# A change to a kernel

A Trainium2 kernel in raw Bass. Each change is traced through the code before it is run; then its result is given, and at the end why.

## The inputs

From the reference program:

~~~python
kernel_name = 'mk_macaron_d1_jaxref_r8_5b4eb3'
~~~

The reference program's inputs, by name, type and shape:

~~~text
L0_attn_u: float32 [8, 512, 128]
L0_attn_W_in: float32 [296, 128]
L0_attn_conv_w: float32 [160, 1, 4]
L0_attn_conv_b: float32 [160]
L0_attn_dt_bias: float32 [8]
L0_attn_A_log: float32 [8]
L0_attn_Dskip: float32 [8]
L0_attn_ln_w: float32 [256]
L0_attn_ln_b: float32 [256]
L0_attn_W_out: float32 [128, 256]
L0_ffn_router_w: float32 [128, 8]
L0_ffn_router_b: float32 [8]
L0_ffn_routed_w1: float32 [8, 128, 64]
L0_ffn_routed_w3: float32 [8, 128, 64]
L0_ffn_routed_w2: float32 [8, 64, 128]
L0_ffn_shared_w1: float32 [2, 128, 64]
L0_ffn_shared_w3: float32 [2, 128, 64]
L0_ffn_shared_w2: float32 [2, 64, 128]
~~~

## The kernel

This version passes the check below. Parts that the changes do not touch are left out, as marked.

~~~python
import concourse.bass as bass
from concourse import mybir
from contextlib import ExitStack
F32 = mybir.dt.float32
F32R = mybir.dt.float32r
BF16 = mybir.dt.bfloat16
ALU = mybir.AluOpType
ACT = mybir.ActivationFunctionType
AX = mybir.AxisListType
P = 128
B, L, D = 8, 512, 128
SEQ_TILES = L // P
TILES = B * SEQ_TILES
E, H, SHARED, TOP = 8, 64, 2, 2
PAIRS = (E + SHARED) // 2
EPS = 1e-5
HEADS, HDIM, STATE, TAPS = 8, 16, 16, 4
CHUNK = 32
BLOCKS = P // CHUNK
CHUNKS = L // CHUNK
HALF = HEADS * HDIM
HGROUPS = HEADS // BLOCKS
GATE_STEP = P // TOP
ARTANH = [1.0 / (2 * k + 1) for k in range(8)]
class Own:
    def __init__(self, engine, sem, base, most):
        self.engine, self.sem, self.base, self.most, self.n = engine, sem, base, most, 0
    def mark(self, instruction):
        self.n += 1
        instruction.then_inc(self.sem, 1)
    def ready(self):
        if self.n:
            self.engine.wait_ge(self.sem, self.base + self.n)
    def link(self, instruction):
        self.mark(instruction)
        self.ready()
    def close(self):
        assert self.n == self.most, self.n
def settle(engine, sem):
    engine.sem_inc(sem, 1)
def split_mm(pe, out, w_hi, w_lo, x_hi, x_lo, start, stop):
    pe.matmul(out, w_hi, x_hi, start=start, stop=False)
    pe.matmul(out, w_hi, x_lo, start=False, stop=False)
    return pe.matmul(out, w_lo, x_hi, start=False, stop=stop)
def run_steps(engine, step):
    step(0, 0, True, False)
    with engine.Fori(0, B // 2 - 1) as k:
        step(k * 2 + 1, 1, False, False)
        step(k * 2 + 2, 0, False, False)
    step(B - 1, 1, False, True)
class Norm:
    def __init__(self, nc, R, ctx, tag):
        def sb(name, shape):
            return [ctx.enter_context(nc.sbuf_tensor(f"{tag}_{name}{p}", shape, F32)) for p in range(2)]
        self.X, self.mhalf, self.settled = R["X"], R["mhalf"], R["settled"]
# ... lines 56 to 61 stand in the diff
        for p in range(2):
            dve.memset(self.mv[p][:, :, 2], EPS)
    def x(self, s, t):
        return self.X[:, bass.ds(s * SEQ_TILES + t, 1), :]
    def stats(self, dve, s):
        for t in range(SEQ_TILES):
            i = dve.bn_stats(self.stats_of[:, t, :], self.x(s, t))
        i.then_inc(self.own, 1)
    def moments(self, dve, s, p, tiles=range(SEQ_TILES)):
        for t in tiles:
            if t == 0:
                dve.wait_ge(self.own, s * 2 + 1)
                settle(dve, self.settled)
            i = dve.bn_aggr(self.mv[p][:, t, 0:2], self.stats_of[:, t, :])
            if t == SEQ_TILES - 1:
                i.then_inc(self.own, 1)
    def variance(self, dve, s, p):
        dve.wait_ge(self.own, s * 2 + 2)
        dve.tensor_reduce(self.ve[p][:, :], self.mv[p][:, :, 1:3], AX.X, ALU.add).then_inc(self.ve_ready, 1)
# ... lines 81 to 102 stand in the diff
    return a.rearrange("p (o e) -> p o e", o=1).to_broadcast([P, SEQ_TILES, E])
class Gates:
    OPS = 18
    def __init__(self, routing, dve, s, p, bank):
        self.r, self.dve, self.s, self.p, self.bank = routing, dve, s, p, bank
        self.own = Own(dve, routing.gate_own, s * self.OPS, self.OPS)
    def chain(self, instruction_of):
        self.own.ready()
        self.own.mark(instruction_of())
    def logits(self):
        self.dve.wait_ge(self.r.logits_ready, self.s + 1)
        v = self.bank[:, 0:SEQ_TILES * 2 * E].rearrange("p (t k e) -> p t k e", k=2, e=E)
        self.chain(lambda: self.dve.tensor_tensor(self.r.biased[:, :, :], v[:, :, 0, :], over_tiles(self.r.R["router_b"][:, :]), ALU.add))
        self.chain(lambda: self.dve.tensor_tensor(self.r.lg[0][:, :, :], v[:, :, 1, :], self.r.biased[:, :, :], ALU.add))
    def largest(self, k):
        self.chain(lambda: self.dve.tensor_reduce(self.r.top[:, k, :], self.r.lg[k][:, :, :], AX.X, ALU.max))
    def equal(self, k):
        self.chain(lambda: self.dve.tensor_tensor(self.r.eq[:, :, :], self.r.lg[k][:, :, :], over_experts(self.r.top[:, k, :]), ALU.is_equal))
    def order(self):
        self.chain(lambda: self.dve.tensor_tensor(self.r.key[:, :, :], self.r.eq[:, :, :], over_tiles(self.r.R["order"]), ALU.mult))
    def first_of(self):
        self.chain(lambda: self.dve.tensor_reduce(self.r.km[:, :], self.r.key[:, :, :], AX.X, ALU.max))
    def mark(self, k):
        self.chain(lambda: self.dve.tensor_tensor(self.r.one[:, :, k, :], self.r.key[:, :, :], over_experts(self.r.km[:, :]), ALU.is_equal))
    def remove(self):
        self.chain(lambda: self.dve.scalar_tensor_tensor(self.r.lg[1][:, :, :], self.r.one[:, :, 0, :], -3.0e38, self.r.lg[0][:, :, :],
                                                    ALU.mult, ALU.add))
    def distance(self):
        self.own.ready()
        self.dve.tensor_tensor(self.r.dm[:, :], self.r.top[:, 1, :], self.r.top[:, 0, :], ALU.subtract).then_inc(self.r.dm_ready, 1)
    def denominator(self):
        self.dve.wait_ge(self.r.ed_ready, self.s + 1)
        self.chain(lambda: self.dve.tensor_reduce(self.r.den[:, :], self.r.ed[:, :, :], AX.X, ALU.add))
    def weights(self):
        self.chain(lambda: self.dve.reciprocal(self.r.gk[:, :, 0], self.r.den[:, :]))
        self.chain(lambda: self.dve.tensor_tensor(self.r.gk[:, :, 1], self.r.ed[:, :, 0], self.r.gk[:, :, 0], ALU.mult))
    def parts(self):
        self.chain(lambda: self.dve.tensor_copy(self.r.gparts[:, :, :, 0], self.r.gk[:, :, :]))
        self.chain(lambda: self.dve.tensor_tensor(self.r.gparts[:, :, :, 1], self.r.gk[:, :, :], self.r.gparts[:, :, :, 0], ALU.subtract))
    def place(self):
        self.own.ready()
        N = SEQ_TILES * TOP
        self.dve.tensor_tensor(self.r.spots[self.p][:, :, :].rearrange("p t (k w e) -> p (t k) w e", k=TOP, e=E)[:, :, 0:2, :],
                          self.r.one[:, :, :, :].rearrange("p t k (o e) -> p (t k) o e", o=1).to_broadcast([P, N, 2, E]),
                          self.r.gparts[:, :, :, :].rearrange("p t k (w o) -> p (t k) w o", o=1).to_broadcast([P, N, 2, E]),
                          ALU.mult).then_inc(self.r.spots_ready, 1)
        self.own.close()
class Routing:
    def __init__(self, nc, R, ctx, tag, norm):
        def sb(name, shape, dt=F32):
            return ctx.enter_context(nc.sbuf_tensor(f"{tag}_{name}", shape, dt))
        self.R, self.norm = R, norm
        self.xh = [sb(f"xh{p}", [P, L], F32R) for p in range(2)]
        self.xl = [sb(f"xl{p}", [P, L], F32R) for p in range(2)]
        self.biased, self.eq = sb("biased", [P, SEQ_TILES, E]), sb("eq", [P, SEQ_TILES, E])
        self.key = sb("key", [P, SEQ_TILES, E])
        self.lg = [sb(f"lg{k}", [P, SEQ_TILES, E]) for k in range(TOP)]
        self.one = sb("one", [P, SEQ_TILES, TOP, E])
        self.top, self.km = sb("top", [P, TOP, SEQ_TILES]), sb("km", [P, SEQ_TILES])
        self.dm, self.ed, self.den = sb("dm", [P, SEQ_TILES]), sb("ed", [P, SEQ_TILES, 2]), sb("den", [P, SEQ_TILES])
        self.gk = sb("gk", [P, SEQ_TILES, TOP])
        self.gparts = sb("gparts", [P, SEQ_TILES, TOP, 2], F32R)
        self.spots = R["spots"]
# ... lines 166 to 170 left out
    def x_turn(self, pe, s, p, bank):
        pe.wait_ge(self.norm.xn_ready, s + 1)
        for t in range(SEQ_TILES):
            i = pe.transpose(bank[:, t * P:(t + 1) * P], self.norm.xn[p][:, t, :], self.R["ident"])
# ... lines 175 to 192 left out
def ffn_phase(nc, tag, R, norm, routing, next_norm, loading, weights, signals, out_dram, constant_columns=()):
    X, ident = R["X"], R["ident"]
    with ExitStack() as ctx:
        def sb(name, shape, dt=F32):
            return ctx.enter_context(nc.sbuf_tensor(f"{tag}_{name}", shape, dt))
# ... lines 198 to 240 left out
        def _(pool):
# ... lines 242 to 247 left out
            if loading:
                pool.wait_ge(loading.core_in, 16)
                norm.power(pool, 0, 0)
                loading.pool_router(pool)
                norm.power(pool, 1, 1)
                routing.softmax_power(pool, 0)
                loading.pool_down(pool)
            def step(s, p, first, last):
                if not first:
                    low_part(s - 1, 4)
                low_part(s, 0)
                if not last:
                    norm.power(pool, s + 2, p)
                low_part(s, 1)
                if last and next_norm:
                    next_norm.power(pool, 0, 0)
                low_part(s, 2)
                if not last:
                    routing.softmax_power(pool, s + 1)
                if last and next_norm:
                    next_norm.power(pool, 1, 1)
                low_part(s, 3)
            run_steps(pool, step)
        @block.scalar
        def _(act):
            def gates_out(s, p):
                act.wait_ge(gTp_ready, s + 1)
                act.activation(gT[p][:, :], PB[:, :], ACT.Copy).then_inc(gT_ready, 1)
            def silu(s, p, c):
                n, b = chunk(s, c), buf(p, c)
                act.wait_ge(up_ready, n + 1)
                act.wait_ge(prod_ready, n - 1 + CREDIT[prod_ready])
                act.activation(sil[b][:, :], PG[b][:, :], ACT.Silu).then_inc(sil_ready, 1)
            def high_part(s, c):
                hidden_written(act, s, c)
                act.wait_ge(down_done, chunk(s, c) + 1 - PAIRS + CREDIT[down_done])
                act.activation(hh[c][:, :], h[c][:, :], ACT.Copy).then_inc(hh_ready, 1)
            def out_copy(s):
                act.wait_ge(down_done, chunk(s, PAIRS) + CREDIT[down_done])
                act.wait_ge(back_ready, s + CREDIT[back_ready])
                act.activation(oT[:, :], PD[:, :], ACT.Copy).then_inc(oT_ready, 1)
            act.sem_inc(oT_ready, CREDIT[oT_ready])
            if loading:
                loading.scalar_loads(act)
                signals.start(act, signals.scalar)
                loading.scalar_router(act)
                loading.scalar_gate(act)
                routing.x_high(act, 0, 0, PT)
                loading.scalar_weights(act)
            def step(s, p, first, last):
                gates_late = first and loading
                silu(s, p, 0)
                if not last:
                    routing.x_high(act, s + 1, 1 - p, PT)
                if not first:
                    high_part(s - 1, 4)
                if not gates_late:
                    gates_out(s, p)
                silu(s, p, 1)
                if gates_late:
                    gates_out(s, p)
                high_part(s, 0)
                silu(s, p, 2)
                high_part(s, 1)
                if not first:
# ... lines 313 to 322 stand in the diff
            def product(s, p, c):
                n, b = chunk(s, c), buf(p, c)
                dve.wait_ge(sil_ready, n + 1)
                if c == 0:
                    dve.wait_ge(hl_ready, n + 1 - PAIRS + CREDIT[hl_ready])
                out = h[0] if c == 0 else pr[b]
                dve.tensor_tensor(out[:, :], sil[b][:, :], PU[b][:, :], ALU.mult).then_inc(prod_ready, 1)
            def gated(s, p, c):
                n, b = chunk(s, c), buf(p, c)
                dve.wait_ge(prod_ready, n + 1 + CREDIT[prod_ready])
                dve.wait_ge(bc_ready, s * ROUTED + c)
                dve.wait_ge(hl_ready, n + 1 - PAIRS + CREDIT[hl_ready])
                dve.tensor_tensor(h[c][:, :], pr[b][:, :], PB[:, :], ALU.mult).then_inc(h_ready, 1)
            def residual(s):
                dve.wait_ge(back_ready, s + 1 + CREDIT[back_ready])
                seq = X[:, bass.ds(s * SEQ_TILES, SEQ_TILES), :]
                dve.tensor_tensor(seq, seq, PT[:, :].rearrange("p (t d) -> p t d", d=D), ALU.add).then_inc(x_done, 1)
            for one_sem in (prod_ready, x_done):
                dve.sem_inc(one_sem, CREDIT[one_sem])
            if loading:
                dve.memset(X[:, TILES:, :], 0.0)
                for one in constant_columns:
                    one.clear(dve)
                for p in range(2):
                    dve.memset(spots[p][:, :, :], 0.0)
                weights.clear(dve)
                signals.start(dve, signals.vector)
                for s in range(2):
                    dve.wait_ge(loading.x_loaded[s], 16)
                    norm.stats(dve, s)
                    norm.moments(dve, s, s)
                    norm.variance(dve, s, s)
                    if s == 0:
                        norm.apply(dve, 0, 0)
                routing.x_low(dve, 0, 0, PT)
                loading.vector_up(dve, 0)
                loading.vector_up(dve, 1)
                dve.wait_ge(loading.core_in, 16)
                dve.wait_ge(loading.router_in, 32)
                g = Gates(routing, dve, 0, 0, PS)
                g.logits()
                g.largest(0)
                norm.apply(dve, 1, 1, [0])
                g.equal(0)
                norm.apply(dve, 1, 1, [1])
                g.order()
                norm.apply(dve, 1, 1, [2])
                g.first_of()
                norm.apply(dve, 1, 1, [3])
                g.mark(0)
                g.remove()
                g.largest(1)
                g.distance()
                g.equal(1)
                g.order()
                g.first_of()
                g.mark(1)
                g.denominator()
                g.weights()
                g.parts()
                g.place()
                dve.wait_ge(loading.x_loaded[2], 16 * (B - 2))
            else:
                g = routing.begun
                g.denominator()
                g.weights()
                g.parts()
                g.place()
            def step(s, p, first, last):
                if last:
                    ahead = next_norm is not None
                    product(s, p, 0)
                    if ahead:
                        next_norm.stats(dve, 0)
                    product(s, p, 1)
                    if ahead:
                        next_norm.moments(dve, 0, 0)
                    gated(s, p, 1)
                    if ahead:
                        next_norm.variance(dve, 0, 0)
                        next_norm.stats(dve, 1)
                    product(s, p, 2)
                    if ahead:
                        next_norm.moments(dve, 1, 1)
                    gated(s, p, 2)
                    if ahead:
                        next_norm.variance(dve, 1, 1)
                    product(s, p, 3)
                    residual(s - 1)
# ... lines 412 to 419 stand in the diff
                norm.stats(dve, s + 2)
                routing.x_low(dve, s + 1, 1 - p, PT)
                norm.moments(dve, s + 2, p)
                product(s, p, 1)
                norm.variance(dve, s + 2, p)
                gated(s, p, 1)
# ... lines 426 to 440 stand in the diff
                if not first:
                    residual(s - 1)
                g.equal(1)
                gated(s, p, 3)
                g.distance()
                g.order()
                g.first_of()
                g.mark(1)
                product(s, p, 4)
                g.denominator()
                g.weights()
                gated(s, p, 4)
                g.parts()
                g.place()
                if first and weights:
                    weights.taps(dve)
            run_steps(dve, step)
            dve.wait_ge(hh_ready, chunk(B - 1, 4) + 1)
            dve.wait_ge(hl_ready, chunk(B - 1, 4) + CREDIT[hl_ready])
            dve.tensor_tensor(hl[4][:, :], h[4][:, :], hh[4][:, :], ALU.subtract).then_inc(hl_ready, 1)
            residual(B - 1)
        @block.tensor
        def _(pe):
            def four(out, src, done):
                for t in range(SEQ_TILES):
                    i = pe.transpose(out(slice(t * P, (t + 1) * P)), src(t), ident)
                i.then_inc(done, 1)
            def gates_turn(s, p):
                pe.wait_ge(spots_ready, s + 1)
                four(lambda cols: PB[:, cols], lambda t: spots[p][:, t, :], gTp_ready)
            def up(s, p, c):
                n, b = chunk(s, c), buf(p, c)
                pe.wait_ge(prod_ready, n - 1 + CREDIT[prod_ready])
                cols = slice(c * P, (c + 1) * P)
                split_mm(pe, PG[b][:, :], R["wg_hi"][:, cols], R["wg_lo"][:, cols], xh[p][:, :], xl[p][:, :], True, True)
                split_mm(pe, PU[b][:, :], R["wu_hi"][:, cols], R["wu_lo"][:, cols], xh[p][:, :], xl[p][:, :], True, True)\
                    .then_inc(up_ready, 1)
            def gates_spread(s, p, c):
                if c == 1:
                    pe.wait_ge(gT_ready, s + 1)
                else:
                    pe.wait_ge(h_ready, s * ROUTED + c - 1)
                pe.matmul(PB[:, :], R["spread_gates"][:, (c - 1) * P:c * P], gT[p][:, :], start=True, stop=True)\
                    .then_inc(bc_ready, 1)
            def down(s, c):
                pe.wait_ge(hl_ready, chunk(s, c) + 1 + CREDIT[hl_ready])
                if c == 0:
                    pe.wait_ge(oT_ready, s + CREDIT[oT_ready])
                cols = slice(c * P, (c + 1) * P)
                split_mm(pe, PD[:, :], R["wd_hi"][:, cols], R["wd_lo"][:, cols], hh[c][:, :], hl[c][:, :],
                         c == 0, c == PAIRS - 1).then_inc(down_done, 1)
            def back(s):
                pe.wait_ge(oT_ready, s + 1 + CREDIT[oT_ready])
                four(lambda cols: PT[:, cols], lambda t: oT[:, t * P:(t + 1) * P], back_ready)
            for one_sem in (down_done, back_ready):
                pe.sem_inc(one_sem, CREDIT[one_sem])
            if loading:
                signals.start(pe, signals.tensor)
                pe.wait_ge(loading.core_in, 16)
                routing.x_turn(pe, 0, 0, PT)
                pe.wait_ge(loading.router_split, 1)
                routing.router(pe, 0, 0, PS)
                pe.wait_ge(loading.up_split, 2)
            def step(s, p, first, last):
                gates_late = first and loading
                up(s, p, 0)
                if not last:
# ... lines 508 to 524 left out
                if not last:
# ... lines 526 to 573 left out
    def sb(name, shape, dt=F32):
        return ctx.enter_context(nc.sbuf_tensor(name, shape, dt))
# ... lines 576 to 588 left out
class Loading:
# ... lines 590 to 605 left out
        for w, which, loaded in ((self.wg, "w1", self.wg_in), (self.wu, "w3", self.wu_in)):
# ... lines 607 to 627 left out
    def scalar_weights(self, act):
# ... lines 629 to 632 left out
        act.activation(self.wd_half[:, :], self.wd[:, :], ACT.Copy, scale=0.5).then_inc(self.halved, 1)
# ... lines 634 to 652 left out
class MambaWeights:
    def __init__(self, nc, R, ins, ctx):
        def sb(name, shape, dt=F32):
            R[name] = ctx.enter_context(nc.sbuf_tensor(name, shape, dt))
            return R[name]
# ... lines 658 to 726 left out
    def taps(self, engine):
        engine.wait_ge(self.rows_in, self.loads[0])
        for t in range(TAPS):
            engine.tensor_scalar(self.tx[:, t, :], self.rx[:, :], self.cw_x[:, t:t + 1], None, ALU.mult)
            i = engine.tensor_scalar(self.tbc[:, t, :], self.rbc[:, :], self.cw_bc[:, t:t + 1], None, ALU.mult)
        i.then_inc(self.taps_ready, 1)
    def vector_skip(self, dve):
        R = self.R
        dve.wait_ge(self.small, self.loads[1])
        dve.tensor_tensor(self.dcol8[:, :], self.dskip[:, :], R["head_of"], ALU.mult).then_inc(self.own_skip, 1)
# ... lines 737 to 740 left out
        dve.tensor_scalar(R["skip"][:, :], R["ident"], self.dcol[:, 0:1], None, ALU.mult)
# ... lines 742 to 756 left out
    def vector_rate(self, dve):
        dve.wait_ge(self.rate_exp, 1)
        dve.tensor_scalar(self.R["decay_rate"][:, :], self.alog[:, :], -1.0, None, ALU.mult).then_inc(self.rate_ready, 1)
# ... lines 760 to 763 left out
    def vector_out(self, dve):
# ... lines 765 to 767 left out
        for j in range(2):
            i = dve.tensor_scalar(self.wo[:, j * D:(j + 1) * D], self.wo_raw[:, j * D:(j + 1) * D], self.lnw[:, j:j + 1],
                                  None, ALU.mult)
# ... lines 771 to 826 left out
def mamba_phase(nc, R, signals, norm, next_norm, next_routing, weights):
    X, bk = R["X"], R["bank"]
    with ExitStack() as ctx:
        def sb(name, shape, dt=F32):
            return ctx.enter_context(nc.sbuf_tensor(f"m_{name}", shape, dt))
# ... lines 832 to 836 left out
        xn, xn_ready = norm.xn, norm.xn_ready
# ... lines 838 to 888 left out
        def tiles(a, n=D):
# ... lines 890 to 898 left out
        def _(pool):
# ... lines 900 to 908 left out
            def spread_decays(s):
# ... lines 910 to 914 left out
                for g, (seg, done) in enumerate(((seg0_ready, r0_ready), (seg1_ready, r1_ready))):
                    before(pool, seg, s)
                    for k in range(2):
# ... lines 918 to 920 left out
                        i = pool.tensor_tensor(Rg[g][k][:, :, :], a.to_broadcast([P, CHUNKS, CHUNK]),
                                               R["causal"].rearrange("p (o l) -> p o l", o=1)
                                               .to_broadcast([P, CHUNKS, CHUNK]), ALU.mult)
                    i.then_inc(done, 1)
            def add_bias(s):
                pool.wait_ge(xn_ready, s + 1)
# ... lines 927 to 935 left out
            def step(s, p, first, last):
# ... lines 937 to 939 left out
                if not last:
                    norm.power(pool, s + 2, p)
                else:
                    next_norm.power(pool, 0, 0)
                    next_norm.power(pool, 1, 1)
                now(pool, cb_ready, s)
                before(pool, yoff_ready, s)
                pool.tensor_tensor(tiles(Cm, P), tiles(Cc, P),
                                   R["own_chunk"][0:NC, :].rearrange("p (o l) -> p o l", o=1)
                                   .to_broadcast([NC, SEQ_TILES, P]), ALU.mult).then_inc(cm_ready, 1)
                if first:
                    states(s)
                if not last:
# ... lines 953 to 956 left out
            run_steps(pool, step)
            out_power(B - 1)
            next_routing.softmax_power(pool, 0)
        @block.scalar
        def _(act):
            def x_high(s, p):
                now(act, xT_ready, s)
                act.activation(xh[p][:, PAD:], PXT[:, :], ACT.Copy).then_inc(xh_ready, 1)
            def dt_exp(s):
                now(act, neg_ready, s)
                act.activation(u[:, :], neg[:, :], ACT.Exp).then_inc(exp_ready, 1)
            def decays(s, p):
                now(act, total_ready, s)
                act.activation(ecd[p][:, :], PS[:, SUM0:SUM0 + 2 * TH], ACT.Exp).then_inc(decay_ready, 1)
            def carries(s):
                before(act, scan_done, s)
                act.activation(carry[:, :, 1:], PS[:, 257:256 + CHUNKS].rearrange("p (o c) -> p o c", o=1)
                               .to_broadcast([P, STATE, CHUNKS - 1]), ACT.Exp).then_inc(carry_ready, 1)
            def states_copy(s):
                now(act, stt_ready, s)
                before(act, yoff_ready, s)
                act.activation(STs[:, :], PSTT[0:NC, :], ACT.Copy).then_inc(states_copied, 1)
            def y_copy(s):
                now(act, yt_ready, s)
                before(act, o_ready, s)
                act.activation(yT[:, :], PYT[:, :], ACT.Copy).then_inc(yT_ready, 1)
            def x_out(s):
                now(act, x_ready, s)
                before(act, y_ready, s)
                act.activation(xc[:, :], PX[:, :], ACT.Silu, bias=R["cb_x"][:, 0:1]).then_inc(xc_ready, 1)
            def bc_out(s):
                now(act, bc_ready, s)
                before(act, cm_ready, s)
                act.activation(Cc[:, :], PBC[0:NC, :], ACT.Silu, bias=R["cb_bc"][0:NC, 0:1])
                act.activation(Bc[:, :], PBC[NC:NC + STATE, :], ACT.Silu, bias=R["cb_bc"][NC:NC + STATE, 0:1])\
                    .then_inc(cb_ready, 1)
            x_high(0, 0)
            weights.scalar_dt(act)
            weights.scalar_conv(act)
            weights.scalar_rate(act)
            dt_exp(0)
            x_out(0)
            weights.scalar_z(act)
            x_high(1, 1)
            bc_out(0)
            def exps(s):
                for g, (seg, m, done) in enumerate(((seg0_ready, m0_ready, e0_ready), (seg1_ready, m1_ready, e1_ready))):
                    now(act, seg, s)
                    before(act, m, s)
                    act.activation(Eg[g][:, :], PSEG[g][:, :], ACT.Exp).then_inc(done, 1)
            def spread_x(s):
                now(act, xdt_ready, s)
                before(act, y_ready, s)
                for c in range(BLOCKS):
                    for b in range(BLOCKS):
                        dst, src = spread_block(c, b)
                        i = act.activation(dst, src, ACT.Copy)
                i.then_inc(xb_ready, 1)
            def step(s, p, first, last):
                if first:
                    decays(0, 0)
                    carries(0)
                    dt_exp(1)
# ... lines 1020 to 1025 stand in the diff
                states_copy(s - 1)
                if not last:
                    x_high(s + 1, 1 - p)
                exps(s)
                if not last:
                    dt_exp(s + 1)
                x_out(s)
# ... lines 1033 to 1041 stand in the diff
            def heads(a, at):
                return a[:, at:at + TH].rearrange("p (h o) -> p h o", o=1).to_broadcast([P, TH, HDIM])
            def per_head(a):
                return a[:, :].rearrange("p (h o) -> p h o", o=HDIM)
            def x_low(s, p):
                now(dve, xh_ready, s)
                dve.tensor_tensor(xl[p][:, PAD:], PXT[:, :], xh[p][:, PAD:], ALU.subtract).then_inc(xl_ready, 1)
            class TimeSteps:
                def __init__(self, s, p):
                    self.s, self.p = s, p
                    self.own = Own(dve, own_time, s * TIME_OPS, TIME_OPS)
                def th(self, a):
                    return a[:, 0:TH].rearrange("p (t h) -> p t h", h=HEADS)
                def part(self, k):
                    return PS[:, 0:2 * TH].rearrange("p (t k h) -> p t k h", k=2, h=HEADS)[:, :, k, :]
                def row(self, a):
                    return a[:, :].rearrange("p (o h) -> p o h", o=1).to_broadcast([P, SEQ_TILES, HEADS])
                def biased(self):
                    now(dve, dt_ready, self.s)
                    return dve.tensor_tensor(self.th(v), self.part(1), self.row(R["dt_bias"]), ALU.add)
                def raw(self):
                    return dve.tensor_tensor(self.th(raw), self.part(0), self.th(v), ALU.add)
                def negative(self):
                    return dve.scalar_tensor_tensor(neg[:, :], raw[:, :], -1.0, raw[:, :], ALU.mult, ALU.min)\
                        .then_inc(neg_ready, 1)
                def positive(self):
                    dve.tensor_scalar(pos[:, :], raw[:, :], 0.0, None, ALU.max)
                def plus_two(self):
                    now(dve, exp_ready, self.s)
                    return dve.tensor_scalar(v[:, :], u[:, :], 2.0, None, ALU.add)
                def inverse(self):
                    return dve.reciprocal(w[:, :], v[:, :])
                def ratio(self):
                    return dve.tensor_tensor(v[:, :], u[:, :], w[:, :], ALU.mult)
                def square(self):
                    return dve.tensor_tensor(w[:, :], v[:, :], v[:, :], ALU.mult)
                def term(self, k):
                    if k == len(ARTANH) - 1:
                        return dve.tensor_scalar(q[:, :], w[:, :], ARTANH[k], None, ALU.mult)
                    return dve.scalar_tensor_tensor(q[:, :], q[:, :], ARTANH[k], w[:, :] if k else v[:, :], ALU.add, ALU.mult)
                def softplus(self):
                    return dve.scalar_tensor_tensor(dt[self.p][:, :], q[:, :], 2.0, pos[:, :], ALU.mult, ALU.add)
                def decay(self):
                    dve.tensor_tensor(self.th(at), self.th(dt[self.p]), self.row(R["decay_rate"]), ALU.mult)\
                        .then_inc(at_ready, 1)
            def block_decays(s):
                now(dve, cum_ready, s)
                dve.tensor_tensor(amask[:, :].rearrange("p (c b) -> p c b", b=BLOCKS),
                                  PS[:, 128:256].rearrange("p (c b) -> p c b", b=BLOCKS),
                                  R["own_block"].rearrange("p (o b) -> p o b", o=1)
                                  .to_broadcast([P, CHUNKS * HGROUPS, BLOCKS]), ALU.mult).then_inc(own_decay, 1)
                dve.tensor_tensor(totX[:, :].rearrange("p (t c) -> p t c", c=BLOCKS),
                                  PS[0:TH, 272:272 + BLOCKS].rearrange("p (o c) -> p o c", o=1)
                                  .to_broadcast([TH, SEQ_TILES, BLOCKS]),
                                  R["own_tile"][0:TH, :].rearrange("p (t c) -> p t c", c=BLOCKS), ALU.mult)\
                    .then_inc(totx_ready, 1)
                dve.wait_ge(own_decay, s + 1)
                before(dve, r1_ready, s)
                dve.tensor_reduce(aB[:, :], amask[:, :].rearrange("p (c b) -> p c b", b=BLOCKS), AX.X, ALU.add)\
                    .then_inc(ab_ready, 1)
            def states_part(s, p):
                now(dve, yoff_ready, s)
                dve.tensor_tensor(per_head(yo), per_head(PYO), heads(ecd[p], 0), ALU.mult).then_inc(yo_ready, 1)
            def y_sum(s):
# ... lines 1106 to 1126 left out
            def z_stats(s):
                now(dve, z_ready, s)
                for t in range(SEQ_TILES):
                    i = dve.bn_stats(stats2[:, t, 1, :], PZ[t // 2][:, (t % 2) * 2 * D:(t % 2) * 2 * D + HALF])
                i.then_inc(zstats_done, 1)
            def decayed(s, g, e, done):
                now(dve, e, s)
                dve.tensor_tensor(Mg[g][:, :, :, :].rearrange("p c t l -> p (c t l)"), Eg[g][:, :], PGR[:, :],
                                  ALU.mult).then_inc(done, 1)
            def residual(s):
# ... lines 1137 to 1139 left out
                for t in range(SEQ_TILES):
                    seq = X[:, bass.ds(s * SEQ_TILES + t, 1), :].rearrange("p o d -> p (o d)")
                    at_col = (t % 2) * 2 * D + HALF
                    i = dve.scalar_tensor_tensor(seq, PZ[t // 2][:, at_col:at_col + D], rstd2[:, t:t + 1], seq,
                                                 ALU.mult, ALU.add)
# ... lines 1145 to 1160 left out
                link(line())
            for k in range(len(ARTANH) - 1, -1, -1):
                link(g.term(k))
            link(g.softplus())
            g.decay()
            g.own.close()
            weights.vector_centre(dve)
            block_decays(0)
            weights.vector_z(dve)
            def xdt_product(s, p):
                now(dve, xt_ready, s)
                before(dve, xb_ready, s)
                dve.tensor_tensor(per_head(xdt), per_head(PXCT), heads(dt[p], 0), ALU.mult).then_inc(xdt_ready, 1)
            def xdec_product(s, p):
                now(dve, xdt_ready, s)
                now(dve, decay_ready, s)
                before(dve, st_ready, s)
                dve.tensor_tensor(per_head(xdec), per_head(xdt), heads(ecd[p], TH), ALU.mult).then_inc(xdec_ready, 1)
            def b_of_chunks(s):
                now(dve, bt_ready, s)
                dve.tensor_tensor(Bm[:, :, :, :],
                                  PBT[:, BT0:BT0 + SEQ_TILES * STATE].rearrange("p (t o n) -> p t o n", t=SEQ_TILES, o=1)
                                  .to_broadcast([P, SEQ_TILES, BLOCKS, STATE]),
                                  R["own_block"].rearrange("p (a c o) -> p a c o", a=1, o=1)
                                  .to_broadcast([P, SEQ_TILES, BLOCKS, STATE]), ALU.mult).then_inc(bm_ready, 1)
            def g_masked(s):
                now(dve, g_ready, s)
                before(dve, g_spread, s)
                dve.tensor_tensor(Gm[:, :, :], tiles(PG, P),
                                  R["causal_block"].rearrange("p (o l) -> p o l", o=1).to_broadcast([P, SEQ_TILES, P]),
                                  ALU.mult).then_inc(gm_ready, 1)
            def scan(s):
                now(dve, st_ready, s)
                now(dve, carry_ready, s)
                before(dve, state_ready, s)
                dve.tensor_tensor_scan(after_chunk[:, :, :].rearrange("p n c -> p (n c)"),
                                       carry[:, :, :].rearrange("p n c -> p (n c)"), PST[:, 0:STATE * CHUNKS],
                                       0.0, ALU.mult, ALU.add).then_inc(scan_done, 1)
            def step(s, p, first, last):
                back = not first
                ahead = not last
                def apart(i, work, *args):
                    g.own.mark(i)
                    if work in (y_stats, y_moments, y_variance):
                        if back:
                            work(s - 1, *args)
                    elif work:
                        work(dve, s + 2, p, *args)
                    g.own.ready()
                def time_lines():
                    apart(g.plus_two(), norm.moments, [0])
                    apart(g.inverse(), norm.moments, [1])
                    apart(g.ratio(), y_moments, 0)
                    apart(g.square(), y_moments, 1)
                    apart(g.term(7), y_moments, 2)
                    apart(g.term(6), y_moments, 3)
                    apart(g.term(5), norm.moments, [2])
                    apart(g.term(4), y_variance)
                    apart(g.term(3), norm.moments, [3])
                    apart(g.term(2), None)
                    apart(g.term(1), norm.variance)
                    apart(g.term(0), None)
                    apart(g.softplus(), None)
# ... lines 1224 to 1240 stand in the diff
                    xdt_product(0, 0)
                    b_of_chunks(0)
                    g_masked(0)
                    g = TimeSteps(1, 1)
                    g.own.link(g.biased())
                    g.own.link(g.raw())
                    g.negative()
                    g.positive()
                    xdec_product(0, 0)
                    time_lines()
                    finish()
                    return
                if ahead:
                    x_low(s + 1, 1 - p)
                    norm.stats(dve, s + 2)
                if back:
                    states_part(s - 1, 1 - p)
                    y_sum(s - 1)
                if ahead:
                    g = TimeSteps(s + 1, 1 - p)
                    apart(g.biased(), y_stats, 0)
                    apart(g.raw(), y_stats, 1)
                    g.negative()
                    g.positive()
                    if back:
                        y_stats(s - 1, 2)
                        y_stats(s - 1, 3)
                    time_lines()
                else:
                    for t in range(SEQ_TILES):
                        y_stats(s - 1, t)
                    next_norm.stats(dve, 0)
                    for t in range(SEQ_TILES):
                        y_moments(s - 1, t)
                    next_norm.moments(dve, 0, 0)
                    y_variance(s - 1)
                    next_norm.variance(dve, 0, 0)
                    next_norm.stats(dve, 1)
                    next_norm.moments(dve, 1, 1)
                    next_norm.variance(dve, 1, 1)
                if back:
                    residual(s - 1)
                xdt_product(s, p)
                if ahead:
                    block_decays(s + 1)
                xdec_product(s, p)
                b_of_chunks(s)
                g_masked(s)
                finish()
            run_steps(dve, step)
            last = B - 1
            next_routing.x_low(dve, 0, 0, NEXT_XT)
            states_part(last, 1)
            y_sum(last)
            g = Gates(next_routing, dve, 0, 0, NEXT_LOGITS)
            g.logits()
            y_stats(last, 0)
            y_stats(last, 1)
            g.largest(0)
            y_stats(last, 2)
            g.equal(0)
            y_stats(last, 3)
            g.order()
            y_moments(last, 0)
            g.first_of()
            y_moments(last, 1)
            g.mark(0)
            y_moments(last, 2)
            g.remove()
            y_moments(last, 3)
            g.largest(1)
            y_variance(last)
# ... lines 1313 to 1317 left out
            residual(last)
            next_routing.begun = g
        @block.tensor
        def _(pe):
# ... lines 1322 to 1325 left out
            def x_turn(s, p):
                pe.wait_ge(xn_ready, s + 1)
                four(lambda t: PXT[:, tile(t)], lambda t: xn[p][:, t, :], R["ident"], xT_ready)
# ... lines 1329 to 1453 left out
            def step(s, p, first, last):
# ... lines 1455 to 1470 left out
                if not last:
# ... lines 1472 to 1475 left out
                if not last:
# ... lines 1477 to 1486 left out
                if not last:
# ... lines 1488 to 1490 left out
                if not last:
# ... lines 1492 to 1502 left out
def program(nc, ins, out):
    with ExitStack() as ctx:
# ... lines 1505 to 1508 left out
        routings = [Routing(nc, R, ctx, tag, norm) for tag, norm in (("ffn1", norms[0]), ("ffn2", norms[2]))]
# ... lines 1510 to 1525 left out
~~~

## The check

Each version is built for the chip and then run in the instruction-level simulator with its race detector on. The run must end, and the outputs must be finite and agree with the reference within bounds. A version can fail by a data race, a semaphore race, a deadlock, NaN or inf, wrong values, a read of memory that it has not written, or a refusal by the build. The simulator fills memory that was never written with NaN and refuses most reads of bytes that still belong to an earlier tile.

## Change 1, to the kernel above

~~~diff
--- before.py
+++ after.py
@@ -56,6 +56,7 @@
         self.stats_of = ctx.enter_context(nc.sbuf_tensor(f"{tag}_stats", [P, SEQ_TILES, 6], F32))
         self.mv, self.ve, self.rstd, self.xn = (sb("mv", [P, SEQ_TILES, 3]), sb("ve", [P, SEQ_TILES]),
                                                 sb("rstd", [P, SEQ_TILES]), sb("xn", [P, SEQ_TILES, D]))
+        self.nmean, self.shift = sb("nmean", [P, SEQ_TILES]), sb("shift", [P, SEQ_TILES])
         self.own, self.ve_ready, self.rstd_ready, self.xn_ready = (
             ctx.enter_context(nc.semaphore(f"{tag}_{n}")) for n in ("norm_own", "ve_ready", "rstd_ready", "xn_ready"))
     def clear(self, dve):
@@ -81,22 +82,25 @@
     def power(self, pool, s, p):
         pool.wait_ge(self.ve_ready, s + 1)
         pool.tensor_tensor(self.rstd[p][:, :], self.ve[p][:, :], self.mhalf, ALU.pow).then_inc(self.rstd_ready, 1)
+        pool.tensor_scalar(self.nmean[p][:, :], self.mv[p][:, :, 0], -1.0, None, ALU.mult)
+        pool.wait_ge(self.rstd_ready, s * 2 + 1)
+        pool.tensor_tensor(self.shift[p][:, :], self.nmean[p][:, :], self.rstd[p][:, :], ALU.mult).then_inc(self.rstd_ready, 1)
     def apply(self, dve, s, p, tiles=range(SEQ_TILES)):
         for t in tiles:
             if t == 0:
-                dve.wait_ge(self.rstd_ready, s + 1)
+                dve.wait_ge(self.rstd_ready, s * 2 + 1)
             i = dve.tensor_scalar(self.xn[p][:, t:t + 1, :], self.x(s, t), self.mv[p][:, t, 0:1],
                                   self.rstd[p][:, t:t + 1], ALU.subtract, ALU.mult)
             if t == SEQ_TILES - 1:
                 i.then_inc(self.xn_ready, 1)
-    def first_moments(self, dve):
-        for s in range(2):
-            self.stats(dve, s)
-            self.moments(dve, s, s)
-            self.variance(dve, s, s)
-    def first_apply(self, dve):
-        for s in range(2):
-            self.apply(dve, s, s)
+    def scaled(self, act, s, p, tiles=range(SEQ_TILES)):
+        for t in tiles:
+            if t == 0:
+                act.wait_ge(self.rstd_ready, s * 2 + 2)
+            i = act.activation(self.xn[p][:, t:t + 1, :], self.x(s, t), ACT.Identity, bias=self.shift[p][:, t:t + 1],
+                               scale=self.rstd[p][:, t:t + 1])
+            if t == SEQ_TILES - 1:
+                i.then_inc(self.xn_ready, 1)
 def over_experts(a):
     return a.rearrange("p (t o) -> p t o", o=1).to_broadcast([P, SEQ_TILES, E])
 def over_tiles(a):
@@ -313,10 +317,18 @@
                     out_copy(s - 1)
                 silu(s, p, 3)
                 high_part(s, 2)
+                if not last:
+                    norm.scaled(act, s + 2, p, [0, 1])
+                elif next_norm:
+                    next_norm.scaled(act, 0, 0)
                 silu(s, p, 4)
                 high_part(s, 3)
+                if not last:
+                    norm.scaled(act, s + 2, p, [2, 3])
             run_steps(act, step)
             high_part(B - 1, 4)
+            if next_norm:
+                next_norm.scaled(act, 1, 1)
             out_copy(B - 1)
         @block.vector
         def _(dve):
@@ -412,8 +424,6 @@
                     gated(s, p, 3)
                     product(s, p, 4)
                     gated(s, p, 4)
-                    if ahead:
-                        next_norm.first_apply(dve)
                     return
                 g = Gates(routing, dve, s + 1, 1 - p, PS)
                 product(s, p, 0)
@@ -426,15 +436,11 @@
                 g.logits()
                 product(s, p, 2)
                 g.largest(0)
-                norm.apply(dve, s + 2, p, [0])
                 g.equal(0)
-                norm.apply(dve, s + 2, p, [1])
                 g.order()
                 gated(s, p, 2)
                 g.first_of()
-                norm.apply(dve, s + 2, p, [2])
                 g.mark(0)
-                norm.apply(dve, s + 2, p, [3])
                 g.remove()
                 product(s, p, 3)
                 g.largest(1)
@@ -1020,6 +1026,7 @@
                     act.wait_ge(xb_cleared, 1)
                     spread_x(0)
                     exps(0)
+                    norm.scaled(act, 2, 0)
                     return
                 decays(s, p)
                 carries(s)
@@ -1033,9 +1040,14 @@
                 y_copy(s - 1)
                 bc_out(s)
                 spread_x(s)
+                if not last:
+                    norm.scaled(act, s + 2, p)
+                else:
+                    next_norm.scaled(act, 0, 0)
             run_steps(act, step)
             states_copy(B - 1)
             next_routing.x_high(act, 0, 0, NEXT_XT)
+            next_norm.scaled(act, 1, 1)
             y_copy(B - 1)
         @block.vector
         def _(dve):
@@ -1224,17 +1236,13 @@
                     g.decay()
                     g.own.close()
                 def finish():
+                    z_stats(s)
                     now(dve, g_spread, s)
                     decayed(s, 0, e0_ready, m0_ready)
                     scan(s)
                     decayed(s, 1, e1_ready, m1_ready)
                     if first:
                         block_decays(1)
-                    z_stats(s)
-                    if ahead:
-                        norm.apply(dve, s + 2, p)
-                    else:
-                        next_norm.first_apply(dve)
                 if first:
                     x_low(1, 1)
                     norm.stats(dve, 2)
~~~

### Trace

**Step 1. The diff in order.**
- `Norm.__init__`: new SBUF buffers `nmean[p]`, `shift[p]`, each [P, 4] F32.
- `power` (Pool): adds a `tensor_scalar` mv → `nmean`, a wait on `rstd_ready` at s*2+1, and a `tensor_tensor` into `shift`. `rstd_ready` now rises by 2 per sequence.
- `apply` (DVE): threshold becomes s*2+1. `first_moments` and `first_apply` are removed.
- `scaled` (ACT) is new: waits s*2+2, writes `xn[p]`, increments `xn_ready`.
- FFN ACT: `scaled` for s+2 is split over two places; `next_norm.scaled` calls are added.
- FFN DVE: four `apply` calls and `first_apply` are removed.
- Mamba ACT: `scaled` added in the first step, at step ends and after the loop.
- Mamba DVE: `z_stats(s)` moves to the head of `finish`; the applies are removed.

**Step 2. Counts on `rstd_ready`.** For s=0 the first increment gives 1 and the shift gives 2. For s=1 they give 3 and 4, and for s=7, 15 and 16. `apply` waits for 1 and 3, and `scaled` for 2s+2, so 6 for s=2 and 16 for s=7. The shift instruction is held behind the rstd increment by the wait, so the two increments of one s cannot swap. All increments come from Pool, and the thresholds match.

**Step 3. Operands inside `power`.** Pool's order for s=0 is:
1. `tensor_tensor(self.rstd...)...then_inc(self.rstd_ready, 1)`
2. `tensor_scalar(self.nmean[p]..., self.mv[p][:, :, 0], -1.0, ...)` with no increment
3. `wait_ge(self.rstd_ready, s * 2 + 1)`
4. `tensor_tensor(self.shift..., self.nmean..., self.rstd...)`

Is `mv` complete at item 2? `variance` waits for `own` at s*2+2, which the last `bn_aggr` raises, and then increments `ve_ready`, on which Pool waits. That read is ordered. Is `rstd` complete at item 4? The wait at 2s+1 is met by item 1, so it is.

Is `nmean` complete at item 4? The wait is met by the completion of item 1, issued before item 2. With s=0, `rstd_ready` can read 1 while item 2 is still executing. Item 2 raises nothing, and no instruction issued after it is waited on before item 4. So the write of `nmean` and its read have no semaphore between them. For s=2, value 5 again comes from item 1 and says nothing of item 2.

Does Pool's own order close this? The Trainium skill's GPSIMD Engine Reference says completion gates what waits on the semaphore and does not hold back the next Pool instruction. Its measured stale case reads partitions owned by another core; here each core reads its own partitions, so the danger on silicon is not that stated case. The page states no write-to-read guarantee for the same core either. The kernel puts a wait at each such dependency it prints: `Own.link`, `moments` waiting on `own`, and `dve.wait_ge(own_decay, s + 1)` before `aB`. The change itself waits for `rstd`, a same-core Pool dependency of exactly the same shape. The `nmean` edge lacks what the `rstd` edge has. This is an unordered read after write at the first `power(pool, 0, 0)`, repeated for every sequence.

**Step 4. ACT operands.** `scaled` uses [P,1] pointers for bias and scale, with F32 SBUF input and output. The ScalarE page allows both pointers and computes func(scale*x+bias), giving x*rstd − mean*rstd. The values agree with the old form. Last writers are Pool for `rstd` and `shift`, ordered by 2s+2. Legal.

**Step 5. Reuse of `mv`, `ve`, `rstd`, `shift`.** Pool now reads `mv[p]`, as DVE used to. Can `moments(s+2)` overwrite it first? In FFN step s≥2 it follows `product(s,0)`, which waits for ACT's `silu(s,0)`; ACT had run `scaled(s)` earlier, behind 2s+2. In the loading phase for s=0 and 1, DVE's `g.denominator` waits on `ed_ready`; `softmax_power(pool, 0)` follows both `power` calls, though its body is left out. In mamba, `plus_two` waits `exp_ready` from `dt_exp(s+1)`, behind `scaled(s+1)` on ACT. The same chains protect `ve`, and through `ve_ready` also `rstd` and `shift`. Nothing breaks here.

**Step 6. `xn` and `X`.** ACT writes `xn[p]` for s+2 in FFN step s after `silu(s,3)`. PE's `x_turn(s)` read precedes `up(s,0)` on PE, whose result `silu` waited for. In mamba, `x_high(s+1)` waits `xT_ready`, which implies the earlier turn of s. ACT reads `X` at s+2 after the DVE stats chain, while `residual` writes s−1, so the regions are disjoint. For `next_norm`, sequences 0 and 1 were finished by earlier residuals, and the stats follow on DVE.

**Step 7. `xn_ready` with two incrementing engines.** In FFN1, DVE raises it to 1 and 2, then ACT to 3. ACT's first `scaled(2)` follows `silu(0,3)`, which needs products issued on DVE after `apply(1,1)`. So value 3 cannot arrive before 2. In the other norms ACT makes all the increments.

**Step 8. Possible waits in a circle.** FFN last step: ACT stands at `next_norm.scaled(0,0)` after `high_part(7,2)`. Pool's power follows `low_part(7,1)`, and DVE's `variance(0)` follows `gated(7,1)`; neither needs later ACT work. `scaled(1,1)` needs `variance(1)`, after `gated(7,2)`, which is also free. In mamba's first step `scaled(2,0)` follows `dt_exp(1)`, the input DVE's `time_lines` needs, so that closes too.

**Step 9. `z_stats` moved.** It waits `z_ready` before `decayed` gives `m0_ready` and `m1_ready`. If PE issued z(s) behind a matmul needing those of the same s, this would stop. The PE body (lines 1455 to 1502) is left out, so this remains open and carries no verdict. `stats2` rows read by `y_moments(s-1)` were consumed earlier on DVE in every step with `back`.

**Step 10. Weighing.** Counts, operand legality, buffer reuse and `xn_ready` hold. The unseen PE order leaves a smaller chance of a hang. The fault met first is in the first `power`: `shift` reads `nmean` behind a wait that an earlier instruction satisfies. The race detector is expected to report it as two unordered accesses to SBUF, even if the values come out right. The main doubt is whether the detector accepts program order on Pool for same-partition data.

Verdict before the run: it fails with a data race (chance of passing: 17 in 100).

### Result

The version failed with a data race.

~~~text
RaceCondition: Single-core race (core 0)
READ(ffn1_nmean0) without proper synchronization with prior op WRITE(ffn1_nmean0) which is Pool instruction #7, but this READ is only synchronized with Pool instructions through #6.
Prior Instruction I-106 :  PL TensorScalarPtr out=[dt.float32@ffn1_nmean0_set:[[4, 128], [1, 4]]] in=[dt.float32@ffn1_mv0_set:[[12, 128], [3, 4]], -1] op0=AluOpType.mult reverse0=False op1=AluOpType.bypass reverse1=False apply_transpose=False is_tensor_scalar_addr=False is_scalar_tensor_tensor=False is_tensor_tensor_scan=False negate_second_output=False 
Current Instruction I-108 :  PL TensorTensor wait:S[ffn1_rstd_ready]>=1 out=[dt.float32@ffn1_shift0_set:[[4, 128], [1, 4]]] in=[dt.float32@ffn1_nmean0_set:[[4, 128], [1, 4]], dt.float32@ffn1_rstd0_set:[[4, 128], [1, 4]]] op=AluOpType.mult  update:S[ffn1_rstd_ready]++1
~~~

## Trying a fix

Step 3 found this: I-106 is the `nmean` write, Pool instruction #7, and I-108 the `shift` multiply. Its wait `ffn1_rstd_ready`>=1 counts only the `rstd` instruction, #6. Writing `nmean` before `rstd` puts both inputs behind that increment and leaves every count alone.

~~~diff
--- before.py
+++ after.py
@@ -82,6 +82,6 @@
     def power(self, pool, s, p):
         pool.wait_ge(self.ve_ready, s + 1)
+        pool.tensor_scalar(self.nmean[p][:, :], self.mv[p][:, :, 0], -1.0, None, ALU.mult)
         pool.tensor_tensor(self.rstd[p][:, :], self.ve[p][:, :], self.mhalf, ALU.pow).then_inc(self.rstd_ready, 1)
-        pool.tensor_scalar(self.nmean[p][:, :], self.mv[p][:, :, 0], -1.0, None, ALU.mult)
         pool.wait_ge(self.rstd_ready, s * 2 + 1)
         pool.tensor_tensor(self.shift[p][:, :], self.nmean[p][:, :], self.rstd[p][:, :], ALU.mult).then_inc(self.rstd_ready, 1)
~~~

The wait at 2s+1 now counts an instruction issued after the `nmean` write, and the message's "through" numbering suggests that this covers it. The swap adds no increment, threshold or buffer, and it also puts the read of `mv` ahead of what `apply` waits for. The main risk is a fault the first one hid, likeliest `z_stats` moved ahead of `decayed`, since the tensor engine's order is left out. Chance of passing: 77 in 100.

The patched version passed the check.

The run confirms the swap: the same two increments and thresholds suffice once `nmean` is written before `rstd`. The patch cures the fault in the simulator; the patched version was not run on a chip. With it, the count that `apply` awaits also covers the `nmean` write. The forecast's doubt about `z_stats` did not come true in this run. No other printed place shows the slip.

## Why change 1 failed

The deciding rule comes from the message: a read on Pool needs a semaphore count that covers the earlier Pool write, or an explicit drain, and issue order alone does not count. The passing run adds that the increment of a later Pool compute instruction covers the one before it. Before the change `power` had one compute instruction, so no Pool result was read there by Pool.

Harm on a chip is not settled. Both operands start at partition 0 and cover all 128, so each Q7 core reads what it wrote itself. The Trainium skill's GPSIMD Engine Reference measures stale reads across different cores.

The trace in hindsight. The verdict before the run was right, and step 3 decided it. The counts of step 2 hold when recounted: 15 and 16 for s=7, and 6 for `scaled` at s=2. Step 9 left open whether moving `z_stats(s)` could stop the tensor engine. The patched version keeps that move and passes, so the simulator settles this doubt for itself, not for the chip. Steps 5 and 9 rested partly on left-out bodies, `softmax_power` and `y_moments`, and step 6 on the left-out place of the x turns in the tensor engine's step. Step 10's doubt about program order on Pool is answered by the message.

To carry over. When a compute instruction reads what an earlier compute instruction of the same engine wrote, with no drain between them, check for each operand that a wait ahead of the read needs, directly or through another engine's wait, an increment from its writer or from a compute instruction of that engine issued after the writer, and cannot be met by earlier increments alone.
